# A change to a kernel

A Trainium2 kernel in raw Bass. Each change is traced through the code before it is run; then its result is given, and at the end why.

## The inputs

From the reference program:

~~~python
kernel_name = 'mk_adaln_d1_jaxref_r8_4af303'
_drawn_inputs = setup_inputs
def setup_inputs(seed: int=0):
    np.random.seed(seed)
    _w = jnp.asarray
    def _L0_attn_setup():
        import jax, jax.numpy as jnp
        import numpy as np
        D = 128
        H = 16
        HD = D // H
        EPS = 1e-06
        def _rmsnorm(x, w):
            xf = x.astype(jnp.float32)
            var = jnp.mean(xf * xf, axis=-1, keepdims=True)
            return (w * (xf * jax.lax.rsqrt(var + EPS))).astype(x.dtype)
        key = jax.random.key(seed)
        ks = jax.random.split(key, 10)
        B, N = (2, 256)
        s = 0.02
        return {'x': jax.random.normal(ks[0], (B, N, D), jnp.float32), 'Wq': jax.random.normal(ks[1], (D, D + H), jnp.float32) * s, 'bq': jnp.zeros((D + H,), jnp.float32), 'Wk': jax.random.normal(ks[2], (D, D), jnp.float32) * s, 'bk': jnp.zeros((D,), jnp.float32), 'Wv': jax.random.normal(ks[3], (D, D), jnp.float32) * s, 'bv': jnp.zeros((D,), jnp.float32), 'Wo': jax.random.normal(ks[4], (D, D), jnp.float32) * s, 'bo': jnp.zeros((D,), jnp.float32), 'qn_w': jnp.ones((HD,), jnp.float32), 'kn_w': jnp.ones((HD,), jnp.float32)}
    _L0_attn_in = _L0_attn_setup()
    def _L0_ffn_setup():
        import jax, jax.numpy as jnp
        import numpy as np
        TOP_K = 2
        key = jax.random.key(seed)
        k1, k2, k3 = jax.random.split(key, 3)
        B, S, H, E, D = (4, 128, 128, 32, 128)
        x = jax.random.normal(k1, (B, S, H), dtype=jnp.float32)
        router_w = jax.random.normal(k2, (E, H), dtype=jnp.float32) * (1.0 / np.sqrt(H))
        bound = float(np.sqrt(6.0 / ((1.0 + 0.01 ** 2) * H)))
        expert_weights = jax.random.uniform(k3, (E, H, D), dtype=jnp.float32, minval=-bound, maxval=bound)
        return {'x': x, 'router_w': router_w, 'expert_weights': expert_weights}
    _L0_ffn_in = _L0_ffn_setup()
    _L0_c = _w((lambda *s: np.random.randn(*s).astype(np.float32) * 0.05)(32, 128))
    _L0_wmod = _w((lambda *s: np.random.randn(*s).astype(np.float32) * 0.05)(128, 6 * 128) * 128 ** (-0.5))
    _d = {'L0_attn_x': _L0_attn_in['x'], 'L0_attn_Wq': _L0_attn_in['Wq'], 'L0_attn_bq': _L0_attn_in['bq'], 'L0_attn_Wk': _L0_attn_in['Wk'], 'L0_attn_bk': _L0_attn_in['bk'], 'L0_attn_Wv': _L0_attn_in['Wv'], 'L0_attn_bv': _L0_attn_in['bv'], 'L0_attn_Wo': _L0_attn_in['Wo'], 'L0_attn_bo': _L0_attn_in['bo'], 'L0_attn_qn_w': _L0_attn_in['qn_w'], 'L0_attn_kn_w': _L0_attn_in['kn_w'], 'L0_ffn_router_w': _L0_ffn_in['router_w'], 'L0_ffn_expert_weights': _L0_ffn_in['expert_weights'], 'L0_c': _L0_c, 'L0_wmod': _L0_wmod}
    _x0 = _d['L0_attn_x']
    _d['L0_attn_x'] = jax.random.normal(jax.random.fold_in(jax.random.key(seed), 1), (32, 256, 128), dtype=_x0.dtype)
    del _x0
    return _d
def setup_inputs(seed=0):
    import zlib
    import numpy as np
    out = dict(_drawn_inputs(seed))
    spreads = {'L0_attn_bq': (0.0, 0.8),
     'L0_attn_bk': (0.0, 2.0),
     'L0_attn_bv': (0.0, 0.8),
     'L0_attn_bo': (0.0, 0.3),
     'L0_attn_qn_w': (1.0, 0.6),
     'L0_attn_kn_w': (1.0, 0.6)}
    factors = {'L0_attn_Wq': 8.0, 'L0_attn_Wk': 8.0, 'L0_attn_Wv': 8.0, 'L0_attn_Wo': 8.0}
    for name, (base, spread) in spreads.items():
        noise = np.random.default_rng([zlib.crc32(name.encode()), seed]).standard_normal(out[name].shape)
        drawn = base * np.exp(spread * noise) if base else spread * noise
        out[name] = jnp.asarray(drawn.astype(out[name].dtype))
    for name, factor in factors.items():
        out[name] = (out[name] * factor).astype(out[name].dtype)
    return out
~~~

## The kernel

This version passes the check below. Parts that the changes do not touch are left out, as marked.

~~~python
import numpy as np
import concourse.bass as bass
import concourse.mybir as mybir
F32 = mybir.dt.float32
BF16 = mybir.dt.bfloat16
I32 = mybir.dt.int32
U32 = mybir.dt.uint32
ALU = mybir.AluOpType
ACT = mybir.ActivationFunctionType
AX = mybir.AxisListType
P = 128
NB, NT = 32, 256
TB = NT // P
H, HD = 16, 8
E, TOPK = 32, 2
TOK = NB * NT
QKVG = 3 * P + H
TERMS = (3, 2, 1)
ROWS = HD * sum(TERMS)
MROW = P - 2
GROUPS = H // 4
VW = 32
CUTS = (0, 6, 12, 18, 25, 32)
# ... lines 24 to 30 stand in the diff
MIX = 2 * TB + 1
REGION = UR + NT * max(hi - lo for lo, hi in zip(CUTS, CUTS[1:]))
ROWS_E = E * REGION
TABLE_STEPS = 10
LEADS = 8
HEADS = TB * 2 * H
MEANS = HEADS + 2 * TB
IOTAS = 9 + 2 * (len(CUTS) - 1)
class Chunk:
    def __init__(self, c):
        self.c, self.par, self.set = c, c % 2, c % SETS
        self.lo, self.hi = CUTS[c], CUTS[c + 1]
        self.least = TOPK * (self.hi - self.lo) * NT // UR
        most = (TOPK * (self.hi - self.lo) * NT + E * (UR - 1)) // UR
        self.groups = -(-most // UG)
        self.units = self.groups * UG
        self.start = self.hi + 8
        assert self.units <= P and self.units - self.least <= E
CHUNKS = [Chunk(c) for c in range(len(CUTS) - 1)]
def chunk_of(n):
    return next(k for k in CHUNKS if k.lo <= n < k.hi)
LN_EPS, RMS_EPS = 1e-5, 1e-6
MEAN_SCALE = (LN_EPS / RMS_EPS / HD) ** 0.5
W_SCALE = (LN_EPS / RMS_EPS) ** 0.5
SCALE = float(HD) ** -0.5
PR = 8
DEPTH = 9
LAG = 5
DRAIN = NB + 3
# ... lines 60 to 81 stand in the diff
def groups_until(g, i):
    return (g - i + XB - 1) // XB
def combined_in(s):
    return COMBINED_IN.get(s)
def ring_order():
    order = []
    def heads(n, hs):
        if 0 <= n < NB:
            order.extend(("head", n, h) for h in hs)
    for s in range(DRAIN):
        g = [group for group, _ in groups_of(s)]
        heads(s - 3, [3])
        if len(groups_of(s - 1)) > 1:
            order.append(("out", groups_of(s - 1)[1][0]))
# ... lines 96 to 105 left out
PLACE = {item: i for i, item in enumerate(RING)}
RINGS = 3
G_DRAIN = sum(len(groups_of(q)) for q in range(DRAIN))
def shared(g):
    return g >= G_DRAIN
BANK = {"hT": 0, "qkv0": 1, "qkv1": 0, "qkT": 0, "mT": 1, "o20": 1, "o21": 0, "onT": 0, "wo": 0, "h2T": 1, "lg": 0, "rank": 1, "tab": 1}
GA, GABO, SB, CB, GB, MODS = range(6)
def build(nc, x, Wq, bq, Wk, bk, Wv, bv, Wo, bo, qn_w, kn_w, router_w, expert_w, c_in, wmod, out):
# ... lines 114 to 123 left out
    with ctx:
        mod_d = dram("mod_d", (NB, MODS * P))
        bias_d = dram("bias_d", (NB, QKVG))
        q_d = dram("q_d", (2, sum(TERMS), P, NT), BF16)
# ... lines 128 to 130 left out
        ys_d = [dram(f"ys_d{k.c}", (k.units * UR, P)) for k in CHUNKS]
# ... lines 132 to 137 left out
        pad_row = sb("pad_row", [P, len(CHUNKS)])
        past_pad = sb("past_pad", [P, len(CHUNKS)])
# ... lines 140 to 192 left out
        on = sb("on", [P, TB, P])
# ... lines 194 to 229 left out
        xs_sb = sb("xs_sb", [P, XB, UG, P])
        xsT = [sb(f"xsT{i}", [P, UG * P]) for i in range(XB)]
        ys_sb = sb("ys_sb", [P, YB, UG, P])
        NPAIR = NB * TOPK * TB
        CH = TOPK * TB * max(k.hi - k.lo for k in CHUNKS)
# ... lines 235 to 237 left out
        yg = sb("yg", [P, FB, TOPK * TB, P])
        x1_f = sb("x1_f", [P, FB, TB, P])
        gb_f = sb("gb_f", [P, FB, P])
# ... lines 241 to 243 left out
        of = sb("of", [P, FB, TB, P])
# ... lines 245 to 248 left out
        ring = [t[:].rearrange("p a b -> p (a b)") for t in st_ps]
# ... lines 250 to 298 left out
        xt_ld = [sem(f"xt_ld{i}") for i in range(XB)]
        xsT_ps, xsT_d, ye_ps, ye_d = sem("xsT_ps"), sem("xsT_d"), sem("ye_ps"), sem("ye_d")
        yt_st = [sem(f"yt_st{i}") for i in range(YB)]
        look = sem("look")
        yg_ld = [sem(f"yg_ld{i}") for i in range(FB)]
        f_ld = [sem(f"f_ld{i}") for i in range(FB)]
        mix_d, of_d = sem("mix_d"), sem("of_d")
        out_st = [sem(f"out_st{i}") for i in range(FB)]
# ... lines 307 to 320 left out
        def norm_stage(ahead, b0, b4):
            lo = 0 if b0 is not None else HEADS if ahead is not None else HEADS + TB
            hi = HEADS + TB if b4 is None else MEANS
            return (ahead.n if ahead is not None else b4.n + LAG), slice(lo, hi)
        def of_norms(task):
            def call(ahead, b0, b4):
                if ahead is not None or b4 is not None:
                    task(*norm_stage(ahead, b0, b4), ahead, b0, b4)
            return call
        def of_batch(task):
            def call(b, *which):
                if b is not None:
                    task(b, *which)
            return call
        def past_first(task, b):
            if b is not None and not (isinstance(b.n, int) and b.n == 0):
# ... lines 337 to 347 left out
        def _(sp):
# ... lines 349 to 387 left out
            def store_parts(b):
# ... lines 389 to 394 left out
                for a, n in enumerate(TERMS):
# ... lines 396 to 400 left out
            def load_heads(b, j):
# ... lines 402 to 410 left out
                loaded = aug_ld[b.par][j]
                sp.dma_start(q_aug[b.par][0:ROWS, hs, :],
                             q_d[b.par].rearrange("a (d h) t -> (a d) h t", h=H)[:, hs]).then_inc(loaded, 16)
                row = 0
                for n in TERMS:
                    sp.dma_start(k_aug[b.par][row:row + n * HD, hs, :],
                                 k_d[b.par, 0:n].rearrange("a (d h) t -> (a d) h t", h=H)[:, hs]).then_inc(loaded, 16)
# ... lines 418 to 422 left out
            def rows_complete(chunk):
                for i in range(2):
                    sp.wait_ge(scat[i], 16 * TOPK * TB * ((chunk.hi + 1 - i) // 2))
                sp.wait_ge(lead_st[chunk.set], 16 * lead_stores[chunk.set])
                sp.wait_ge(table_d, chunk.c + 1)
            def load_group(chunk, g, local):
                if local == 0:
                    rows_complete(chunk)
                wait(sp, xsT_ps, g - (XB - 1))
                n = UG // 2 if shared(g) else UG
                rows = unit_values(mybir.EngineType.SP, chunk, local * UG, n, ROWS_E - UR)
                for k in range(n):
                    sp.dma_start(xs_sb[:, g % XB, k, :], xs_d[chunk.set][bass.ds(rows[k], UR), :]).then_inc(xt_ld[g % XB], 16)
# ... lines 436 to 441 stand in the diff
                sp.dma_start(x1_f[:, b % FB], x1_d[b].rearrange("(p t) f -> p t f", t=TB)).then_inc(f_ld[b % FB], 16)
                mod_rows(gb_f[:, b % FB], f_ld[b % FB], b, GB, 1)
            def final_store(b):
                sp.wait_ge(of_d, b + 1)
                sp.dma_start(out[b].rearrange("(p t) f -> p t f", t=TB), of[:, b % FB]).then_inc(out_st[b % FB], 16)
            def step(s, ahead, b0, b1, b2, b3, b4, b5, b6, b7, b8):
                load_bias(b0)
                load_x_norm(ahead)
                load_heads(b2, 1)
                load_x_out(b4)
                load_groups(s + 1)
                store_parts(b1)
                if combined_in(s - 2) is not None:
# ... lines 455 to 480 stand in the diff
        def _(gp):
            nc.gpsimd.memset(ones_f[:], 1.0).then_inc(gp_const, 1)
            nc.gpsimd.memset(ones_b[:], 1.0).then_inc(gp_const, 1)
            gp.wait_ge(gp_const, 2)
            nc.gpsimd.affine_select(out=ident[:], in_=ones_f[:], pattern=[[1, P]], compare_op=ALU.is_equal,
                                    fill=0.0, base=0, channel_multiplier=-1).then_inc(gp_const, 1)
            nc.gpsimd.affine_select(out=tri[:], in_=ones_b[:], pattern=[[1, P]], compare_op=ALU.is_gt,
                                    fill=0.0, base=0, channel_multiplier=-1).then_inc(gp_const, 1)
            for dst, pattern, mult in (
                (iota_e, [[1, E]], 0), (iota_p, [[1, 1]], 1), (iota_c, [[P, E]], 0), (unit0, [[REGION // UR, E]], 0), (carry0, [[REGION, E]], 0),
            ):
                base = {"unit0": 1, "carry0": UR}.get(dst.name, 0)
                nc.gpsimd.iota(dst[:], pattern=pattern, base=base, channel_multiplier=mult,
                               allow_small_or_imprecise_dtypes=True).then_inc(gp_const, 1)
            for k in CHUNKS:
                for dst, step_, base in ((pad_row, REGION, -k.least * REGION), (past_pad, UR - REGION, k.least * REGION)):
                    nc.gpsimd.iota(dst[:, k.c:k.c + 1], pattern=[[1, 1]], base=base, channel_multiplier=step_,
# ... lines 498 to 558 left out
            def x_plus_bias(b):
                wait(gp, xo_ld[b.par], 32 * (b.nth + 1))
                wait(gp, x1_done, b.n)
                gp.nop(nofuse=True)
                nc.gpsimd.tensor_tensor(xga[:], x_o[:, b.par], mod_o[:, b.par, 1:2, :].broadcast_to([P, TB, P]),
                                        ALU.add).then_inc(xga_d, 1)
            @of_batch
            def scale_wo(b):
                wait(gp, xo_ld[b.par], 32 * (b.nth + 1))
                wait(gp, wo_ps, b.n - 1)
                gp.nop(nofuse=True)
                nc.gpsimd.tensor_tensor(wo_b[:, b.par], wo[:], mod_o[:, b.par, 0, :], ALU.mult).then_inc(wob_d, 1)
            @of_batch
            def scale_ln2(b):
                wait(gp, xh2_d, b.n + 1)
                wait(gp, h2_d, b.n)
                gp.nop(nofuse=True)
                nc.gpsimd.tensor_tensor(h2a[:], xh2[:], mod_o[:, b.par, 3:4, :].broadcast_to([P, TB, P]),
                                        ALU.mult).then_inc(h2a_d, 1)
            @of_batch
            def shift_ln2(b):
                wait(gp, h2a_d, b.n + 1)
                wait(gp, scat[b.par], 64 * b.nth)
                gp.nop(nofuse=True)
                nc.gpsimd.tensor_tensor(h2[:, b.par], h2a[:], mod_o[:, b.par, 2:3, :].broadcast_to([P, TB, P]),
                                        ALU.add).then_inc(h2_d, 1)
            @of_batch
            def less_largest(b):
                wait(gp, top_d, b.n + 1)
                wait(gp, elg_d, b.n)
                gp.nop(nofuse=True)
                nc.gpsimd.tensor_tensor(dlg[:, :, 0:E], lg[:], top[:, :, 0:1].broadcast_to([P, TB, E]), ALU.subtract).then_inc(dlg_d, 1)
                nc.gpsimd.tensor_tensor(dlg[:, :, E:E + TOPK], top[:, :, 0:TOPK], top[:, :, 0:1].broadcast_to([P, TB, TOPK]),
                                ALU.subtract).then_inc(dlg_d, 1)
            @of_batch
            def chosen(b):
                wait(gp, oh_d, b.n + 1)
                wait(gp, rank_ps, b.n)
                gp.nop(nofuse=True)
                nc.gpsimd.tensor_tensor(mask[:], oh[:, 0], oh[:, 1], ALU.add).then_inc(mask_d, 1)
# ... lines 599 to 608 left out
            def keep_index(b):
                wait(gp, topi_d, b.n + 1)
                gp.nop(nofuse=True)
                nc.gpsimd.tensor_copy(idx_all[:, bass.ts(b.n, TOPK * TB)].rearrange("p (j t) -> p j t", t=TB),
                                      topi[:, :, 0:TOPK].rearrange("p t j -> p j t")).then_inc(idxa_d, 1)
            @of_batch
            def keep_weights(b):
                wait(gp, rsum_d, b.n + 1)
                gp.nop(nofuse=True)
                nc.gpsimd.tensor_tensor(p_all[:, bass.ts(b.n, TOPK * TB)].rearrange("p (j t) -> p j t", t=TB),
                                        elg[:, :, E:E + TOPK].rearrange("p t j -> p j t"),
                                        rsum[:].unsqueeze(1).broadcast_to([P, TOPK, TB]), ALU.mult).then_inc(p_d, 1)
            @of_batch
            def keep_slot(b):
                wait(gp, slot_d, b.n + 1)
                gp.nop(nofuse=True)
                nc.gpsimd.tensor_copy(slot_all[:, bass.ts(b.n, TOPK * TB)], slot[:, b.par]).then_inc(slota_d, 1)
            @of_batch
            def scatter(b, k):
                chunk = chunk_of(b.n)
                if chunk.c >= SETS and b.n == chunk.lo and k == 0:
                    gp.wait_ge(xsT_ps, CHUNKS[chunk.c - SETS].base + CHUNKS[chunk.c - SETS].groups)
# ... lines 631 to 634 left out
            def gather(n, ks):
                chunk = chunk_of(n)
                if n == chunk.lo and ks[0] == 0:
                    gp.wait_ge(look, 4 * (chunk.c + 1))
                    for i in range(YB):
                        gp.wait_ge(yt_st[i], 16 * groups_until(chunk.base + chunk.groups, i))
                if ks[0] == 0:
                    wait(gp, mix_d, MIX * (n - FB) + 2 * TB)
                gp.nop(nofuse=True)
                for k in ks:
                    pair = n * TOPK * TB + k
                    nc.gpsimd.indirect_dma_start(
                        yg[:, n % FB, k, :], None, ys_d[chunk.c],
                        bass.IndirectOffsetOnAxis(ap=gidx[:, pair:pair + 1], axis=0)).then_inc(yg_ld[n % FB], 16)
            def gather_in(s, *ks):
                if combined_in(s) is not None:
                    gather(combined_in(s), ks)
            def attention_step(s, ahead, b0, b1, b2, b3, b4, b5, b6, b7, b8):
# ... lines 653 to 655 left out
                x_plus_bias(b4)
                scale_wo(b4)
                low_part(b1)
                keep_slot(b7)
                scale_wqkv(b0)
                gather_in(s, 2)
                chosen(b6)
                scale_ln2(b5)
                keep_index(b6)
                chosen_ranks(b6)
                shift_ln2(b5)
# ... lines 667 to 670 left out
                scatter(b6, 0)
                scatter(b6, 1)
                keep_weights(b8)
                scatter(b6, 2)
                less_largest(b6)
                norm_qk(b0, 0)
                norm_qk(b0, 1)
            def drain_step(s, ahead, b0, b1, b2, b3, b4, b5, b6, b7, b8):
                if s == DRAIN:
                    scatter(b7, 3)
                gather_in(s, 0, 1)
                for k in range(TOPK * TB):
                    scatter(b6, k)
                gather_in(s, 2, 3)
            def step(s, *batches):
                if s < DRAIN:
                    attention_step(s, *batches)
# ... lines 688 to 695 stand in the diff
            act.wait_ge(c_ld, 16)
            nc.scalar.activation(sc[:], c_sb[:], ACT.Exp, scale=-1.0).then_inc(s_exp, 1)
            for dst, src in (
                (wqkv[:, 2 * P:3 * P], Wv), (wqkv[:, 3 * P:QKVG], Wq[:, P:P + H]),
                (bqkv[:, 2 * P:3 * P], bv.partition_broadcast(NB)), (bqkv[:, 3 * P:QKVG], bq[P:P + H].partition_broadcast(NB)),
            ):
                act.dma_start(dst, src).then_inc(w_ld, 16)
            for dst, src in ((rw[:], router_w), (wo[:], Wo), (bo_b[:], bo.partition_broadcast(NB))):
                act.dma_start(dst, src).then_inc(loads, 16)
            for k, w in enumerate((qn_w, kn_w)):
# ... lines 706 to 719 left out
            def norms_log(k, part, ahead, b0, b4):
                wait(act, mv_d, k + 1)
                if b0 is not None:
# ... lines 723 to 760 left out
            def gate_exp(b):
# ... lines 762 to 766 left out
                elif b.n < 8 * SETS:
# ... lines 768 to 796 left out
            def on_transposed(b):
                wait(act, onT_ps, b.n + 1)
                wait(act, wo_ps, b.n)
                nc.scalar.activation(onT[:], misc[BANK["onT"]][:, 0:NT], ACT.Copy).then_inc(onT_d, 1)
# ... lines 801 to 806 left out
            def h2_transposed(b):
                wait(act, h2T_ps, b.n + 1)
                wait(act, lg_ps, b.n)
                nc.scalar.activation(h2T[:], misc[BANK["h2T"]][:, 0:NT], ACT.Copy).then_inc(h2T_d, 1)
# ... lines 811 to 816 left out
            def rows_in(g):
                act.wait_ge(xsT_ps, g + 1)
                wait(act, ye_ps, g - (XB - 1))
                nc.scalar.activation(xsT[g % XB][:], in_bank(g), ACT.Copy).then_inc(xsT_d, 1)
            def load_half(chunk, g, local):
                if local == 0:
                    for i in range(2):
                        act.wait_ge(scat[i], 16 * TOPK * TB * ((chunk.hi + 1 - i) // 2))
                    act.wait_ge(lead_st[chunk.set], 16 * lead_stores[chunk.set])
                    act.wait_ge(table_d, chunk.c + 1)
                wait(act, xsT_ps, g - (XB - 1))
                rows = unit_values(mybir.EngineType.Activation, chunk, local * UG + UG // 2, UG // 2, ROWS_E - UR)
                for k in range(UG // 2):
# ... lines 830 to 839 stand in the diff
                nc.scalar.activation(ys_sb[:, g % YB].rearrange("p k f -> p (k f)"), out_bank(g), ACT.Copy).then_inc(ye_d, 1)
            def store_group(chunk, g, local):
                act.wait_ge(ye_d, g + 1)
                act.dma_start(ys_d[chunk.c][local * UG * UR:(local + 1) * UG * UR, :].rearrange("(u p) f -> p u f", p=P),
                              ys_sb[:, g % YB]).then_inc(yt_st[g % YB], 16)
            def group_in(s, i):
                if i < len(groups_of(s)):
                    rows_in(groups_of(s)[i][0])
                    load_behind(groups_of(s)[i][0])
            def group_back(s, i):
                if i < len(groups_of(s)):
                    rows_back(groups_of(s)[i][0])
            def group_stored(s, i):
                if i < len(groups_of(s)):
                    store_group(GROUPS_IN[s][0], *groups_of(s)[i])
            def attention_step(s, ahead, b0, b1, b2, b3, b4, b5, b6, b7, b8):
# ... lines 856 to 858 left out
                group_back(s - 1, 1)
                exp_head(b3, 4)
                exp_head(b3, 5)
                group_stored(s - 1, 1)
# ... lines 863 to 867 left out
                group_in(s, 0)
                ln2_normalise(b5)
# ... lines 870 to 872 left out
                on_transposed(b4)
# ... lines 874 to 878 left out
                group_back(s, 0)
                exp_head(b3, 13)
                exp_head(b3, 14)
                group_stored(s, 0)
                group_in(s, 1)
# ... lines 884 to 888 left out
                h2_transposed(b5)
                norms_seed(ahead, b0, b4)
                router_exp(b7)
                out_transposed(b3, 3)
                exp_head(b2, 0)
                exp_head(b2, 1)
            def drain_step(s, ahead, b0, b1, b2, b3, b4, b5, b6, b7, b8):
                if s == DRAIN:
# ... lines 897 to 937 stand in the diff
            v.memset(eps[:, 0:1], LN_EPS).then_inc(dve_const, 1)
            v.memset(eps[:, 1:2], RMS_EPS).then_inc(dve_const, 1)
            dve.wait_ge(s_exp, 1)
            v.tensor_scalar(sgn[:], sc[:], 1.0, None, ALU.add).then_inc(s_e1, 1)
            dve.wait_ge(s_e1, 1)
            v.reciprocal(mag[:], sgn[:]).then_inc(s_e1, 1)
            dve.wait_ge(s_e1, 2)
            v.tensor_tensor(sc[:], c_sb[:], mag[:], ALU.mult).then_inc(s_sc, 1)
            @of_norms
            def norms_stats(k, part, ahead, b0, b4):
                if ahead is not None:
# ... lines 949 to 951 left out
                if b4 is not None:
# ... lines 953 to 957 left out
            def norms_aggregate(k, part, ahead, b0, b4):
                wait(dve, st_d, k + 1)
                dve.nop(nofuse=True)
                for t in range(TB if ahead is None else 0, TB if b4 is None else 2 * TB):
# ... lines 962 to 972 left out
            def norms_newton_c(k, part, ahead, b0, b4):
                if ahead is not None:
                    wait(dve, xh1_d, ahead.n)
                if b4 is not None:
                    wait(dve, xh2_d, b4.n)
                if b0 is not None:
# ... lines 979 to 982 left out
            def norms_shift(k, part, ahead, b0, b4):
                lo, hi = (TB if ahead is None else 0), (TB if b4 is None else 2 * TB)
                wait(dve, rstd_d, k + 1)
                v.scalar_tensor_tensor(shift[:, lo:hi], mv[:, 0, HEADS + lo:HEADS + hi], -1.0, rstd[:, HEADS + lo:HEADS + hi],
                                       ALU.mult, ALU.mult).then_inc(shift_d, 1)
            first = Batch(0, 0, 0)
            norms_stats(first, None, None)
            norms_aggregate(first, None, None)
            norms_newton_a(first, None, None)
            norms_newton_b(first, None, None)
            norms_newton_c(first, None, None)
            norms_shift(first, None, None)
# ... lines 995 to 1035 left out
            def rest_part(b):
                wait(dve, hi_d, 2 * (b.n + 1))
                wait(dve, lo_d, b.n)
                for k in range(2):
                    ins = v.scalar_tensor_tensor(rest[:, k], misc[BANK["qkT"]][:, k * NT:(k + 1) * NT], w_col[:, k:k + 1],
# ... lines 1041 to 1075 left out
            def logits_out(b):
                wait(dve, lg_ps, b.n + 1)
                wait(dve, dlg_d, 2 * b.n)
                v.tensor_copy(lg[:].rearrange("p t e -> p (t e)"), misc[BANK["lg"]][:, 0:TB * E]).then_inc(lg_d, 1)
            @of_batch
            def top_logits(b):
                wait(dve, lg_d, b.n + 1)
                dve.nop(nofuse=True)
                for t in range(TB):
                    ins = v.max(top[:, t], lg[:, t])
                ins.then_inc(top_d, 1)
            @of_batch
            def top_experts(b):
                wait(dve, top_d, b.n + 1)
                wait(dve, idxa_d, b.n)
                dve.nop(nofuse=True)
                for t in range(TB):
                    ins = v.max_index(topi[:, t], top[:, t], lg[:, t])
                ins.then_inc(topi_d, 1)
            @of_batch
            def one_hot(b):
                wait(dve, topi_d, b.n + 1)
                wait(dve, mask_d, b.n)
                wait(dve, ohr_d, b.n)
                v.tensor_tensor(oh[:], iota_e[:].unsqueeze(1).unsqueeze(1).broadcast_to([P, TOPK, TB, E]),
                                topi[:, :, 0:TOPK].rearrange("p t j -> p j t").unsqueeze(3).broadcast_to([P, TOPK, TB, E]),
                                ALU.is_equal).then_inc(oh_d, 1)
            @of_batch
            def router_sum(b):
                wait(dve, elg_d, b.n + 1)
                v.tensor_reduce(esum[:], elg[:, :, 0:E], AX.X, ALU.add).then_inc(esum_d, 1)
            @of_batch
            def router_inverse(b):
                wait(dve, esum_d, b.n + 1)
                wait(dve, p_d, b.n)
                v.reciprocal(rsum[:], esum[:]).then_inc(rsum_d, 1)
            def counted(b):
                chunk = chunk_of(b.n)
# ... lines 1114 to 1122 left out
            def add_counts(b):
                wait(dve, rk_d, b.n + 1)
                v.tensor_tensor(carry[:, chunk_of(b.n).par], misc[BANK["rank"]][:, TB * E:(TB + 1) * E], counted(b),
# ... lines 1126 to 1133 left out
            def unit_table(chunk, k):
                def done(ins):
                    ins.then_inc(tab, 1)
                count, first = carry[:, chunk.par], ufirst[:, chunk.par]
                if k == 0:
                    dve.wait_ge(gp_const, IOTAS)
                    dve.wait_ge(carry_d, chunk.hi)
                wait(dve, tab, TABLE_STEPS * chunk.c + k)
                if k == 0:
                    done(v.tensor_scalar(ucount[:], count, 1.0 / UR, 0.5 - 0.5 / UR, ALU.mult, ALU.add))
                elif k == 1:
                    done(v.tensor_tensor(nunit[:], ucount[:], unit0[:], ALU.subtract))
                elif k == 2:
                    done(v.tensor_tensor_scan(uend[:], ones_f[:, 0:E], nunit[:], 0.0, ALU.mult, ALU.add))
                elif k == 3:
                    done(v.tensor_tensor(ubeg[:], uend[:], nunit[:], ALU.subtract))
                elif k == 4:
                    done(v.scalar_tensor_tensor(first, uend[:], -float(UR), count, ALU.mult, ALU.add))
                elif k == 5:
                    done(v.tensor_scalar(uge[:], ubeg[:], iota_p[:, 0:1], None, ALU.is_le))
                elif k == 6:
                    done(v.scalar_tensor_tensor(uin[:], uend[:], iota_p[:, 0:1], uge[:], ALU.is_gt, ALU.mult))
                elif k == 7:
                    v.scalar_tensor_tensor(usel[:, 0], first, past_pad[:, chunk.c:chunk.c + 1], uin[:], ALU.add, ALU.mult)
                    done(v.tensor_tensor(usel[:, 1], iota_c[:], uin[:], ALU.mult))
                elif k == 8:
                    done(v.tensor_reduce(ucol[:], usel[:], AX.X, ALU.add))
                else:
                    done(v.tensor_tensor(ucol[:, 0:1], ucol[:, 0:1], pad_row[:, chunk.c:chunk.c + 1], ALU.add))
            def table_in(s, k):
                for chunk in INNER:
                    if s == chunk.hi + 6:
                        unit_table(chunk, k)
            def table_out(s):
                for chunk in CHUNKS:
                    if s == chunk.hi + 6:
                        dve.wait_ge(tab_ps, chunk.c + 1)
                        v.tensor_copy(table[0:1, chunk.par, :], misc[BANK["tab"]][0:1, 0:2 * P]).then_inc(table_d, 1)
            def look_up(chunk, k):
                n = TOPK * TB * (chunk.hi - chunk.lo)
                pairs = slice(TOPK * TB * chunk.lo, TOPK * TB * chunk.hi)
                if k == 0:
                    dve.wait_ge(slota_d, chunk.hi)
                    dve.wait_ge(idxa_d, chunk.hi)
# ... lines 1178 to 1181 left out
                elif k == 1:
                    v.tensor_tensor(ohd[:, 0:n], ohd[:, 0:n], ufirst[:, chunk.par].unsqueeze(1).broadcast_to([P, n, E]),
                                    ALU.mult).then_inc(look, 1)
                elif k == 2:
# ... lines 1186 to 1188 left out
            def look_up_in(s):
                for chunk in INNER:
                    if 0 <= s - (chunk.end - 4) < 4:
                        look_up(chunk, s - (chunk.end - 4))
            def combine(b):
                i = b % FB
                wait(dve, p_d, b + 1)
                wait(dve, yg_ld[i], 64 * (b // FB + 1))
                wait(dve, f_ld[i], 32 * (b // FB + 1))
# ... lines 1198 to 1208 left out
                wait(dve, out_st[i], 16 * (b // FB))
                v.tensor_tensor(of[:, i], yb[:], x1_f[:, i], ALU.add).then_inc(of_d, 1)
            def attention_step(s, ahead, b0, b1, b2, b3, b4, b5, b6, b7, b8):
                max_head(b2, 4)
                top_logits(b6)
# ... lines 1214 to 1223 left out
                top_experts(b6)
# ... lines 1225 to 1232 left out
                one_hot(b6)
# ... lines 1234 to 1239 left out
                ranks(b6)
                max_head(b2, 14)
                table_in(s, 9)
                add_counts(b6)
                max_head(b2, 15)
                residual(b4)
                router_sum(b8)
                qkv_out(b0, 0)
                router_inverse(b8)
                slot_number(b6)
# ... lines 1250 to 1254 left out
                if combined_in(s - 1) is not None:
                    combine(combined_in(s - 1))
# ... lines 1257 to 1264 left out
                table_out(s)
                logits_out(b5)
            @of_batch
            def x_plus_bias(b):
                wait(dve, xo_ld[b.par], 32 * (b.nth + 1))
                wait(dve, x1_done, b.n)
                dve.wait_ge(xga_d, b.n)
                v.tensor_tensor(xga[:], x_o[:, b.par], mod_o[:, b.par, 1:2, :].broadcast_to([P, TB, P]),
                                ALU.add).then_inc(xga_d, 1)
            @of_batch
            def scale_wo(b):
                wait(dve, xo_ld[b.par], 32 * (b.nth + 1))
                wait(dve, wo_ps, b.n - 1)
                dve.wait_ge(wob_d, b.n)
                v.tensor_tensor(wo_b[:, b.par], wo[:], mod_o[:, b.par, 0, :], ALU.mult).then_inc(wob_d, 1)
            @of_batch
            def scale_ln2(b):
                wait(dve, xh2_d, b.n + 1)
                wait(dve, h2_d, b.n)
                dve.wait_ge(h2a_d, b.n)
                v.tensor_tensor(h2a[:], xh2[:], mod_o[:, b.par, 3:4, :].broadcast_to([P, TB, P]), ALU.mult).then_inc(h2a_d, 1)
            @of_batch
            def shift_ln2(b):
                wait(dve, h2a_d, b.n + 1)
                wait(dve, scat[b.par], 64 * b.nth)
                dve.wait_ge(h2_d, b.n)
                v.tensor_tensor(h2[:, b.par], h2a[:], mod_o[:, b.par, 2:3, :].broadcast_to([P, TB, P]), ALU.add).then_inc(h2_d, 1)
            @of_batch
            def less_largest(b):
                wait(dve, top_d, b.n + 1)
                wait(dve, elg_d, b.n)
                dve.wait_ge(dlg_d, 2 * b.n)
                v.tensor_tensor(dlg[:, :, 0:E], lg[:], top[:, :, 0:1].broadcast_to([P, TB, E]), ALU.subtract).then_inc(dlg_d, 1)
                v.tensor_tensor(dlg[:, :, E:E + TOPK], top[:, :, 0:TOPK], top[:, :, 0:1].broadcast_to([P, TB, TOPK]),
                                ALU.subtract).then_inc(dlg_d, 1)
            @of_batch
            def chosen(b):
                wait(dve, oh_d, b.n + 1)
                wait(dve, rank_ps, b.n)
                dve.wait_ge(mask_d, b.n)
                v.tensor_tensor(mask[:], oh[:, 0], oh[:, 1], ALU.add).then_inc(mask_d, 1)
# ... lines 1306 to 1314 left out
            def keep_index(b):
                wait(dve, topi_d, b.n + 1)
                dve.wait_ge(idxa_d, b.n)
                v.tensor_copy(idx_all[:, bass.ts(b.n, TOPK * TB)].rearrange("p (j t) -> p j t", t=TB),
                              topi[:, :, 0:TOPK].rearrange("p t j -> p j t")).then_inc(idxa_d, 1)
            @of_batch
            def keep_weights(b):
                wait(dve, rsum_d, b.n + 1)
                dve.wait_ge(p_d, b.n)
                v.tensor_tensor(p_all[:, bass.ts(b.n, TOPK * TB)].rearrange("p (j t) -> p j t", t=TB),
                                elg[:, :, E:E + TOPK].rearrange("p t j -> p j t"),
                                rsum[:].unsqueeze(1).broadcast_to([P, TOPK, TB]), ALU.mult).then_inc(p_d, 1)
            @of_batch
            def keep_slot(b):
                wait(dve, slot_d, b.n + 1)
                dve.wait_ge(slota_d, b.n)
                v.tensor_copy(slot_all[:, bass.ts(b.n, TOPK * TB)], slot[:, b.par]).then_inc(slota_d, 1)
# ... lines 1332 to 1382 stand in the diff
                    look_up(LAST, b - first)
        @block.tensor
        def _(pe):
            t_ = nc.tensor
            pe.wait_ge(gp_const, 4)
            pe.wait_ge(s_sc, 1)
            t_.transpose(misc[0][:, 0:NB], sc[:], ident[0:NB, 0:NB]).then_inc(cT_ps, 1)
# ... lines 1390 to 1400 left out
            free = [(rwT_done, 1), (caT_d, 1)]
# ... lines 1402 to 1410 left out
            def take(item, b):
                bank = BANK[item]
                if free[bank] is not None:
                    wait(pe, *free[bank])
                free[bank] = emptied(item, b)
# ... lines 1416 to 1455 left out
            def wait_ring(*item):
                if PLACE[item] >= RINGS:
# ... lines 1458 to 1460 left out
                    elif kind == "in":
# ... lines 1462 to 1499 left out
            def transpose_on(b):
                wait(pe, on_d, TB * (b.n + 1))
                bank = take("onT", b)
                for qc in range(TB):
                    last = t_.transpose(bank[:, qc * P:(qc + 1) * P], on[:, qc], ident[:])
                last.then_inc(onT_ps, 1)
# ... lines 1506 to 1521 left out
            def logits(b):
                wait(pe, h2T_d, b.n + 1)
                bank = take("lg", b)
                for t in range(TB):
                    last = t_.matmul(bank[:, t * E:(t + 1) * E], h2T[:, t * P:(t + 1) * P], rwT[:], start=True, stop=True)
                last.then_inc(lg_ps, 1)
            @of_batch
            def count_before(b):
# ... lines 1530 to 1538 left out
            def table_turned(s):
                for chunk in CHUNKS:
                    if s == chunk.hi + 6:
# ... lines 1542 to 1546 left out
            def rows_turned(g):
                pe.wait_ge(xt_ld[g % XB], 16 * UG * (g // XB + 1))
# ... lines 1549 to 1555 left out
                for k in range(UG):
                    last = t_.transpose(in_bank(g)[:, k * P:(k + 1) * P], xs_sb[:, g % XB, k, :], ident[:])
                last.then_inc(xsT_ps, 1)
            def rows_times_expert(chunk, g, local):
                columns = unit_values(mybir.EngineType.PE, chunk, P + local * UG, UG, (E - 1) * P)
# ... lines 1561 to 1568 left out
                for k in range(UG):
                    last = t_.matmul(out_bank(g)[:, k * P:(k + 1) * P], xsT[g % XB][:, k * P:(k + 1) * P],
                                     we[:, bass.ds(columns[k], P)], start=True, stop=True)
                last.then_inc(ye_ps, 1)
            def expert_rows(s, i):
                if i < len(groups_of(s)):
                    if s == INNER[0].start and i == 0:
                        pe.wait_ge(we_ld, 16)
                    rows_turned(groups_of(s)[i][0])
            def expert_out(s, i):
                if i < len(groups_of(s)):
                    pe.wait_ge(table_d, GROUPS_IN[s][0].c + 1)
                    rows_times_expert(GROUPS_IN[s][0], *groups_of(s)[i])
            def attention_step(s, ahead, b0, b1, b2, b3, b4, b5, b6, b7, b8):
# ... lines 1583 to 1585 left out
                expert_out(s - 1, 1)
# ... lines 1587 to 1597 left out
                expert_rows(s, 0)
# ... lines 1599 to 1605 left out
                count_before(b6)
# ... lines 1607 to 1612 left out
                expert_out(s, 0)
# ... lines 1614 to 1617 left out
                expert_rows(s, 1)
# ... lines 1619 to 1623 left out
                transpose_h2(b5)
# ... lines 1625 to 1629 left out
                logits(b5)
                scores_k(b2, 1)
                scores_k(b2, 2)
                table_turned(s)
                scores_q(b1, 4)
                transpose_out(b3, 0)
            def drain_step(s, ahead, b0, b1, b2, b3, b4, b5, b6, b7, b8):
                if s == DRAIN:
                    expert_out(s - 1, 1)
# ... lines 1639 to 1656 stand in the diff
                else:
# ... lines 1658 to 1668 stand in the diff
    import concourse.bacc as bacc
    from concourse.bass_utils import run_bass_kernel_spmd
    nc = bacc.Bacc("TRN2", target_bir_lowering=False, num_devices=1)
    arrays, args = {}, []
    for name in _INS:
        a = np.ascontiguousarray(inputs[name])
        arrays[f"in_{name}"] = a
        args.append(nc.dram_tensor(f"in_{name}", a.shape, mybir.dt.from_np(a.dtype), kind="ExternalInput").ap())
# ... lines 1677 to 1680 left out
~~~

## The check

Each version is built for the chip and then run in the instruction-level simulator with its race detector on. The run must end, and the outputs must be finite and agree with the reference within bounds. A version can fail by a data race, a semaphore race, a deadlock, NaN or inf, wrong values, a read of memory that it has not written, or a refusal by the build. The simulator fills memory that was never written with NaN and refuses most reads of bytes that still belong to an earlier tile.

## Change 1, to the kernel above

~~~diff
--- before.py
+++ after.py
@@ -24,7 +24,7 @@
 SETS = 3
 UR = P
 UG = 4
-PS, PD = 2, 4
+PS, PD = 2, 2
 XB = 4
 YB = 4
 FB = 4
@@ -60,22 +60,26 @@
 INNER, LAST = CHUNKS[:-1], CHUNKS[-1]
 STEPS = NB + DEPTH - 1
 def schedule():
-    groups, g, free = {}, 0, 0
+    groups, g, free, behind = {}, 0, 0, []
     for k in INNER:
         k.base, at, local = g, max(k.start, free), 0
-        while local < k.groups:
+        while local < k.groups and at < DRAIN + 3:
             n = min(PS if at < DRAIN else PD, k.groups - local)
             groups[at] = (k, [(g + i, local + i) for i in range(n)])
             g, local, at = g + n, local + n, at + 1
-        k.end = free = at
+        assert k is INNER[-1] or local == k.groups
+        behind += [(k, g + i, local + i) for i in range(k.groups - local)]
+        g += k.groups - local
+        k.end = free = at if local == k.groups else STEPS
     LAST.base = g
+    behind += [(LAST, g + i, i) for i in range(LAST.groups)]
     combined, n = {}, 0
     for s in range(STEPS):
         if n < LAST.lo and s > chunk_of(n).end:
             combined[s] = n
             n += 1
-    return groups, combined
-GROUPS_IN, COMBINED_IN = schedule()
+    return groups, combined, behind
+GROUPS_IN, COMBINED_IN, BEHIND = schedule()
 COMBINED = len(COMBINED_IN)
 def groups_of(s):
     return GROUPS_IN[s][1] if s in GROUPS_IN else []
@@ -436,6 +440,9 @@
             def load_groups(s):
                 for g, local in groups_of(s):
                     load_group(GROUPS_IN[s][0], g, local)
+                if s >= DRAIN + 3:
+                    for chunk, g, local in BEHIND[2 * (s - DRAIN - 3):2 * (s - DRAIN - 2)]:
+                        load_group(chunk, g, local)
             def final_loads(b):
                 sp.wait_ge(x1_st[b % 2], 16 * (b // 2 + 1))
                 wait(sp, of_d, b - (FB - 1))
@@ -455,26 +462,26 @@
                     final_store(combined_in(s - 2))
                 if combined_in(s) is not None:
                     final_loads(combined_in(s))
-                if s == LAST.hi + 6:
-                    for local in range(XB):
-                        load_group(LAST, LAST.base + local, local)
                 load_heads(b1, 0)
                 load_max_rows(b2)
                 store_x1(b4)
             run(step)
-            stored = COMBINED - 2
-            for n in range(COMBINED, stored + FB):
-                final_loads(n)
-            for local in range(XB, LAST.groups):
-                load_group(LAST, LAST.base + local, local)
-                if local % 2 == 1:
+            stored = sum(at < STEPS - 2 for at in COMBINED_IN)
+            loaded = COMBINED
+            for i in range(XB, len(BEHIND)):
+                load_group(*BEHIND[i])
+                if i % 2 == 1 and loaded < stored + FB:
+                    final_loads(loaded)
+                    loaded += 1
+                elif i % 2 == 1:
                     final_store(stored)
-                    final_loads(stored + FB)
-                    stored += 1
+                    final_loads(loaded)
+                    stored, loaded = stored + 1, loaded + 1
             for n in range(stored, NB):
+                while loaded < min(n + FB, NB):
+                    final_loads(loaded)
+                    loaded += 1
                 final_store(n)
-                if n + FB < NB:
-                    final_loads(n + FB)
             for i in range(FB):
                 sp.wait_ge(out_st[i], 16 * NB // FB)
         @block.gpsimd
@@ -688,8 +695,15 @@
                 else:
                     drain_step(s, *batches)
             run(step)
+            done = BEHIND[0][1] + 2
             for n in range(COMBINED, NB):
-                gather(n, range(TOPK * TB))
+                for k in range(0, TOPK * TB, 2):
+                    gather(n, (k, k + 1))
+                    if chunk_of(n) is INNER[-1]:
+                        done = max(done, LAST.base - 1)
+                    if done < LAST.base + LAST.groups - 1:
+                        done += 1
+                        gp.wait_ge(ye_ps, done)
         @block.scalar
         def _(act):
             act.preload_act_table_set("natural_log_exp_and_others")
@@ -830,10 +844,9 @@
                     act.dma_start(xs_sb[:, g % XB, UG // 2 + k, :],
                                   xs_d[chunk.set][bass.ds(rows[k], UR), :]).then_inc(xt_ld[g % XB], 16)
             def load_behind(g):
-                for chunk in CHUNKS:
-                    local = g + XB - chunk.base
-                    if shared(g + XB) and 0 <= local < chunk.groups and not (chunk is LAST and local < XB):
-                        load_half(chunk, g + XB, local)
+                places = [(GROUPS_IN[q][0], *group) for q in sorted(GROUPS_IN) for group in groups_of(q)] + BEHIND
+                if shared(g + XB) and g + XB < len(places):
+                    load_half(*places[g + XB])
             def rows_back(g):
                 act.wait_ge(ye_ps, g + 1)
                 wait(act, yt_st[g % YB], 16 * (g // YB))
@@ -897,41 +910,31 @@
                     group_back(s - 1, 1)
                     group_stored(s - 1, 1)
                 ln2_normalise(b5)
+                group_in(s, 0)
+                on_transposed(b4)
+                group_in(s, 1)
+                h2_transposed(b5)
                 router_exp(b7)
-                group_in(s, 0)
-                group_in(s, 1)
-                on_transposed(b4)
                 group_back(s, 0)
-                group_in(s, 2)
-                h2_transposed(b5)
-                group_stored(s, 0)
                 norms_log(ahead, b0, b4)
                 norms_seed(ahead, b0, b4)
                 group_back(s, 1)
-                group_in(s, 3)
+                group_stored(s, 0)
                 group_stored(s, 1)
-                group_back(s, 2)
-                group_stored(s, 2)
-                group_back(s, 3)
-                group_stored(s, 3)
-                if s == LAST.hi + 6:
-                    for local in range(XB):
-                        load_half(LAST, LAST.base + local, local)
             def step(s, *batches):
                 if s < DRAIN:
                     attention_step(s, *batches)
                 else:
                     drain_step(s, *batches)
             run(step)
-            rows_in(LAST.base)
-            load_behind(LAST.base)
-            for local in range(LAST.groups):
-                g = LAST.base + local
-                if local + 1 < LAST.groups:
+            rows_in(BEHIND[0][1])
+            load_behind(BEHIND[0][1])
+            for i, (chunk, g, local) in enumerate(BEHIND):
+                if i + 1 < len(BEHIND):
                     rows_in(g + 1)
                     load_behind(g + 1)
                 rows_back(g)
-                store_group(LAST, g, local)
+                store_group(chunk, g, local)
         @block.vector
         def _(dve):
             v = nc.vector
@@ -1332,51 +1335,51 @@
             def drain_step(s, ahead, b0, b1, b2, b3, b4, b5, b6, b7, b8):
                 if s == DRAIN:
                     keep_slot(b7)
-                router_sum(b8)
-                top_logits(b6)
-                router_inverse(b8)
-                top_experts(b6)
-                one_hot(b6)
-                chosen(b6)
-                keep_weights(b8)
-                keep_index(b6)
+                table_out(s)
                 for qc in range(TB):
                     denominator(b4, qc)
                 factor(b4)
                 for qc in range(TB):
                     gated_out(b4, qc)
+                top_logits(b6)
+                scale_ln2(b5)
+                shift_ln2(b5)
+                top_experts(b6)
+                one_hot(b6)
+                chosen(b6)
+                router_sum(b8)
+                router_inverse(b8)
+                keep_weights(b8)
+                scale_wo(b4)
+                x_plus_bias(b4)
                 ranks(b6)
                 add_counts(b6)
                 chosen_ranks(b6)
                 slot_number(b6)
-                scale_ln2(b5)
-                shift_ln2(b5)
-                scale_wo(b4)
-                x_plus_bias(b4)
-                keep_slot(b6)
-                less_largest(b6)
                 residual(b4)
                 if b6 is not None and b6.n == NB - 1:
                     for k in range(TABLE_STEPS):
                         unit_table(LAST, k)
                 norms_stats(ahead, b0, b4)
                 norms_aggregate(ahead, b0, b4)
+                less_largest(b6)
+                logits_out(b5)
                 norms_newton_a(ahead, b0, b4)
                 norms_newton_b(ahead, b0, b4)
                 norms_newton_c(ahead, b0, b4)
                 norms_shift(ahead, b0, b4)
-                logits_out(b5)
+                keep_index(b6)
+                keep_slot(b6)
                 look_up_in(s)
                 if combined_in(s - 1) is not None:
                     combine(combined_in(s - 1))
-                table_out(s)
             def step(s, *batches):
                 if s < DRAIN:
                     attention_step(s, *batches)
                 else:
                     drain_step(s, *batches)
             run(step)
-            first = combined_in(STEPS - 2) + 1
+            first = sum(at < STEPS - 1 for at in COMBINED_IN)
             for b in range(first, NB):
                 combine(b)
                 if b - first < 4:
@@ -1639,18 +1642,14 @@
                 table_turned(s)
                 transpose_out(b4, 1)
                 expert_rows(s, 0)
+                transpose_on(b4)
+                count_before(b6)
                 expert_rows(s, 1)
-                count_before(b6)
-                transpose_on(b4)
-                expert_out(s, 0)
-                expert_rows(s, 2)
                 transpose_h2(b5)
                 project_out(b4)
+                expert_out(s, 0)
+                logits(b5)
                 expert_out(s, 1)
-                expert_rows(s, 3)
-                logits(b5)
-                expert_out(s, 2)
-                expert_out(s, 3)
             def step(s, *batches):
                 if s < DRAIN:
                     attention_step(s, *batches)
@@ -1658,11 +1657,11 @@
                     drain_step(s, *batches)
             run(step)
             pe.wait_ge(table_d, LAST.c + 1)
-            rows_turned(LAST.base)
-            for local in range(LAST.groups):
-                if local + 1 < LAST.groups:
-                    rows_turned(LAST.base + local + 1)
-                rows_times_expert(LAST, LAST.base + local, local)
+            rows_turned(BEHIND[0][1])
+            for i, (chunk, g, local) in enumerate(BEHIND):
+                if i + 1 < len(BEHIND):
+                    rows_turned(g + 1)
+                rows_times_expert(chunk, g, local)
 _INS = ['L0_attn_x', 'L0_attn_Wq', 'L0_attn_bq', 'L0_attn_Wk', 'L0_attn_bk', 'L0_attn_Wv', 'L0_attn_bv', 'L0_attn_Wo',
         'L0_attn_bo', 'L0_attn_qn_w', 'L0_attn_kn_w', 'L0_ffn_router_w', 'L0_ffn_expert_weights', 'L0_c', 'L0_wmod']
 def kernel(**inputs):
~~~

### Trace

1. Hunks, in the diff's order.
   - `PD` goes from 4 to 2.
   - `schedule` stops INNER groups at step `DRAIN + 3` and returns `BEHIND`.
   - SP `load_groups` also loads a slice of `BEHIND` (`xs_sb`, `xt_ld`, `xsT_ps`).
   - SP `step` drops the LAST preload. The SP tail is rewritten (`of`, `f_ld`, `out_st`).
   - The GpSimd tail splits gathers in pairs, with waits on `ye_ps`.
   - ACT `load_behind` uses `places`. Its drain and tail are reordered, with groups 2 and 3 removed.
   - DVE drain is reordered, and `first` is computed by counting.
   - PE drain and tail are reordered (banks 0 and 1, ring, `xsT_ps`, `ye_ps`).

2. Schedule by hand. A chunk of 6 batches has (3072+4064)//128 = 55 units, so 14 groups. A chunk of 7 has 7648//128 = 59, so 15 groups. `DRAIN` = 35 and `STEPS` = 40. c0 runs in steps 14..20 (groups 0..13), c1 in 21..27 (14..27), c2 in 28..34 (28..41). c3 starts at 35 and takes two groups in each of 35, 36, 37 (42..47). Nine remain: g 48..56, local 6..14. `LAST.base` = 57, with 57..71 behind. `len(BEHIND)` = 24 and `BEHIND[0][1]` = 48. The assert holds because c3 is `INNER[-1]`.

3. Combined steps: c0.end = 21 gives n 0..5 at s 22..27. c1.end = 28 gives 6..11 at 29..34. c2.end = 35 gives 12..15 at 36..39. `COMBINED` = 16, `stored` = 14 (steps below 38), `first` = 15 (steps below 39). These equal the old values 16-2 and 14+1. They also show that step 39 is run: in the passing code `stored` = 14 leaves store 13 to the loop, which is `final_store(combined_in(s - 2))` at s = 39.

4. ACT loads: does `places[g + XB]` name the right group? The list is in group order, 0..47 and then `BEHIND`, so index equals g. `rows_in(44)` to `rows_in(47)` (steps 36, 37) load the halves of 48..51. In the tail, g = 48 loads 52, and so on up to g = 67, which loads 71. Each shared group gets exactly two ACT DMAs, worth 32.

5. SP loads: how many groups of `BEHIND` does the loop issue? `step` calls `load_groups(s + 1)`. The added branch is `if s >= DRAIN + 3`, slicing `BEHIND[2 * (s - DRAIN - 3):2 * (s - DRAIN - 2)]`.
   - Step 37, argument 38: [0:2], g 48, 49.
   - Step 38, argument 39: [2:4], g 50, 51.
   - Step 39, argument 40: [4:6], g 52, 53.

   Nothing caps the argument at 39. Before the change `groups_of(40)` was empty, so this last call did nothing.

6. The tail begins `for i in range(XB, len(BEHIND))`, with XB = 4, so i = 4 and 5 are g 52 and 53 again. Does some wait in `load_group` hold the repeat? For g = 52 it is `wait(sp, xsT_ps, g - (XB - 1))`, i.e. 49, which the first load already needed. For g = 53 it is 50, the same. `rows_complete` runs only at local 0, and these are locals 10 and 11. The first copy can proceed: PE turns group 48 once `table_d` is 5 (DVE step 38) and `xt_ld[0]` is 64*13 = 832, fed by SP at step 37 and ACT at step 36. So the SP does not hang there.

7. Between the two copies the SP does `final_store(13)` (waits `of_d` >= 14) and `final_loads(15)` (waits `x1_st` and `of_d` 12). Neither waits on `xt_ld`. Each copy writes `xs_sb[:, 0, 0:2, :]` for g = 52 and `xs_sb[:, 1, 0:2, :]` for g = 53. By the Trainium skill's page on DMA, two DMAs through one queue or engine are not ordered in completion; only a wait on the first one's completion semaphore gives the order. So two unordered DMAs write the same SBUF bytes. The data is equal, but the accesses remain unordered.

8. The reader: `rows_turned(52)` waits `16 * UG * (g // XB + 1)` = 64*14 = 896 on `xt_ld[0]`. From 832, the first SP copy gives 864 and the repeat gives 896, with ACT's 32 not needed. PE may therefore transpose before ACT's half (k = 2, 3) lands. If instead the first SP copy and ACT's half fill the count, the repeated SP write can land while PE reads k = 0, 1. Every later wait on `xt_ld[0]` and `xt_ld[1]` is 32 too easy. This is a semaphore fault as well, but it follows from the same repeated DMA.

9. GpSimd tail, is there a cycle? `done` starts at 50. n = 16, 17 wait for 51..54. Then n = 18 first waits for stores up to group 57, and `done` becomes 57. SP at i = 17 does `final_store(18)`, having issued g = 65; gather 18 needs only groups up to 56. At i = 23, `final_store(21)` needs gather 21, behind `ye_ps` 63, with g = 71 issued. Each demand trails the loads, so no cycle shows. `look` reaches 16 for c3, since `end` = 40 puts its four look-ups at steps 36..39.

10. DVE and PE drain. `less_largest(b6)` now precedes `logits_out(b5)`, whose wait `dlg_d` 2*b.n is met by it. `table_out` comes first at step 38, and its `tab_ps` comes from `table_turned(38)`, printed early on PE. Its inputs were made by `unit_table(LAST, k)` at step 37. PE `transpose_on` precedes `expert_rows(s, 1)`, matching ACT's `on_transposed` before `group_in(s, 1)`. `scale_wo` no longer sits behind anything that needs `project_out`. The bodies of `take`/`emptied` and some ring waits are left out, so they are not judged.

11. Weighing. The certain fault is the third slice, `BEHIND[4:6]`, issued at step 39 and repeated at i = 4, 5. It is present on every schedule. The first thing met is the unordered write-write on `xs_sb` slot 0; the short-counted `xt_ld` wait and the read against the repeated write come after it. A detector could name the semaphore first, but the overlapping DMAs are issued earlier. The forecast is a data race.

Verdict before the run: it fails with a data race (chance of passing: 5 in 100).

### Result

The version failed with a data race.

~~~text
RaceCondition: Single-core race (core 0)
WRITE(xs_sb) without proper synchronization with prior op WRITE(xs_sb) that updates xt_ld0 to 848, but this WRITE only waited on xt_ld0 >= 832. Both are SDMA packets (numbered per (queue, engine) ring, over the whole run, in the order their producers registered them): prior is packets on HWDGE queue of SP (qSPDynamicHW) engines 0,1,2,3,4,5,6,7,8,9,10,11,12,13,14,15 (#815 on engine 0); current is packets on HWDGE queue of SP (qSPDynamicHW) engines 0,1,2,3,4,5,6,7,8,9,10,11,12,13,14,15 (#822 on engine 0): same ring (engine 0), but no packet from #815 up to (not including) #822 carries DMB or WB, [cut]
Prior Instruction I-2662 :  SP DMACopy out=[dt.float32@xs_sb_set:[[2048, 128], [1, 128]], R64[SP_bcreg0_lo:SP_bcreg0_hi]] in=[dt.float32@xs_d0_set:R[SP_tmp_2660][[128, 128], [1, 128]], R64[SP_bcreg0_lo:SP_bcreg0_hi]] queue=qSPDynamicHW mode=Copy oob_is_err=True cce_op=AluOpType.bypass single_packet=False ant_dge_precooked=True  update:S[xt_ld0]+=16
Current Instruction I-2700 :  SP DMACopy out=[dt.float32@xs_sb_set:[[2048, 128], [1, 128]], R64[SP_bcreg0_lo:SP_bcreg0_hi]] in=[dt.float32@xs_d0_set:R[SP_tmp_2698][[128, 128], [1, 128]], R64[SP_bcreg0_lo:SP_bcreg0_hi]] queue=qSPDynamicHW mode=Copy oob_is_err=True cce_op=AluOpType.bypass single_packet=False ant_dge_precooked=True  update:S[xt_ld0]+=16
~~~

## Trying a fix

Steps 5 to 7 hold. The message's two `xs_sb` writes are the first-row copies of group 52: the prior raises `xt_ld0` from 832 to 848, while the current waited only for 832. Capping the preload at `XB` groups matches the tail's start, and supplies each SP half once.

~~~diff
--- before.py
+++ after.py
@@ -442,5 +442,5 @@
                     load_group(GROUPS_IN[s][0], g, local)
                 if s >= DRAIN + 3:
-                    for chunk, g, local in BEHIND[2 * (s - DRAIN - 3):2 * (s - DRAIN - 2)]:
+                    for chunk, g, local in BEHIND[:XB][2 * (s - DRAIN - 3):2 * (s - DRAIN - 2)]:
                         load_group(chunk, g, local)
             def final_loads(b):
~~~

Arguments 38 and 39 now load groups 48 to 51, argument 40 gives an empty slice, and the tail takes 52 to 71 once each. Every shared group adds 32 from SP and 32 from ACT, so `rows_turned(52)` at 896 needs both halves. No copy is added and no wait is removed. The remaining risk is a second fault in the reordered drain or in left-out bank waits; the printed waits show no cycle. Chance of passing: 77 in 100.

The patched version passed the check.

The pass confirms, in the simulator, that with the slice capped no group is loaded by both the preload and the tail. It was not run on a chip. The patch cures the fault: it removes the duplicate copies and adds no wait or order. The words "no wait is removed" above are too strong: the two early calls go together with their waits on `xsT_ps` for 49 and 50, and the tail's calls for the same groups keep equal waits. It gives up no part of the change, since the tail still issues groups 52 and 53. The start of the tail's `range(XB, len(BEHIND))` is another place where the overlap could be taken away; that was not tried.

## Why change 1 failed

By the Trainium skill's DMA page, one queue does not order two writes. Before the change the call with argument 40 was harmless, because `groups_of(40)` is empty. On a chip the bytes of the two copies are equal, but the extra 32 could let PE's wait for 896 pass without ACT's half, and a late repeat could land over group 56; the failing version was not run there.

The trace in hindsight. The forecast was right. Step 5 decided it, with the slice [4:6] at step 39; steps 6 and 7 showed that no wait separates the copies.

Details in two steps are false. Step 9: "waits for stores up to group 57". The wait is `groups_until(chunk.base + chunk.groups, i)` with 42 + 15 = 57 as an exclusive bound, so the last group is 56, as the same step later says. Step 10 reports two changes of order that the diff does not make: `less_largest(b6)` already preceded `logits_out(b5)` in the old drain step, and `scale_wo(b4)` already stood before `residual(b4)`, with nothing ahead of it in either order that needs the same step's `project_out(b4)`. Step 10 also calls the body of `take` left out, but its wait on `free[bank]` is printed; `emptied`, which chooses what that wait is for, is left out.

Step 8's short count follows from the same repeat. The message does not name it, and the patched version lacks it. The pass settles, in the simulator, the doubts about the tail order in step 9 and the drain order in step 10, part of which rested on the left-out `emptied` and ring lines.

To carry over. When a prefetch called with `s + 1` gains a branch indexed by its argument, evaluate it at the last step and check that the tail loop starts exactly where its slices end. Count a repeated DMA's semaphore increments too, even when it writes equal bytes.
